# A change to a kernel

A Trainium2 kernel in Tile for eight cores. Each change is traced through the code before it is run; then its result is given, and at the end why.

## The inputs

From the reference program:

~~~python
kernel_name = 'mk_seq_preln_d1_jaxref_r8_f2b9a6'
_drawn_inputs = setup_float32
def setup_float32(seed: int=0):
    np.random.seed(seed)
    _w = jnp.asarray
    def _L0_attn_setup():
        import jax, jax.numpy as jnp
        import numpy as np
        D_MODEL = 256
        N_HEADS = 16
        N_KV = 4
        GROUP = N_HEADS // N_KV
        D_K = D_MODEL // N_HEADS
        D_V = D_MODEL // N_KV
        THETA = 10000.0
        Q_DIM = N_HEADS * D_K
        K_DIM = N_KV * D_K
        V_DIM = N_KV * D_V
        def _apply_rope(t, sin, cos):
            half = t.shape[-1] // 2
            x1, x2 = (t[..., :half], t[..., half:])
            rot = jnp.concatenate([-x2, x1], axis=-1)
            return t * cos + rot * sin
        key = jax.random.key(0)
        k1, k2, k3 = jax.random.split(key, 3)
        x = jax.random.normal(k1, (2, 256, D_MODEL), dtype=jnp.float32)
        W_attn = jax.random.normal(k2, (D_MODEL, Q_DIM + K_DIM + V_DIM), dtype=jnp.float32) * 0.02
        W_out = jax.random.normal(k3, (N_HEADS * D_V, D_MODEL), dtype=jnp.float32) * 0.02
        b_out = jnp.zeros((D_MODEL,), dtype=jnp.float32)
        return {'x': x, 'W_attn': W_attn, 'W_out': W_out, 'b_out': b_out}
    _L0_attn_in = _L0_attn_setup()
    def _L0_ffn_setup():
        import jax, jax.numpy as jnp
        import numpy as np
        EPS = 1e-08
        def _quantize(w):
            gamma = jnp.mean(jnp.abs(w))
            return jnp.clip(jnp.round(w / (gamma + EPS)), -1.0, 1.0)
        def _bitlinear(x, w):
            return jnp.matmul(x, _quantize(w).T)
        key = jax.random.key(0)
        k1, k2, k3, k4 = jax.random.split(key, 4)
        d, h = (256, 704)
        x = jax.random.normal(k1, (4, 256, d), dtype=jnp.float32)
        w1 = jax.random.normal(k2, (h, d), dtype=jnp.float32)
        w2 = jax.random.normal(k3, (h, d), dtype=jnp.float32)
        w3 = jax.random.normal(k4, (d, h), dtype=jnp.float32)
        return {'x': x, 'w1': w1, 'w2': w2, 'w3': w3}
    _L0_ffn_in = _L0_ffn_setup()
    _d = {'L0_attn_x': _L0_attn_in['x'], 'L0_attn_W_attn': _L0_attn_in['W_attn'], 'L0_attn_W_out': _L0_attn_in['W_out'], 'L0_attn_b_out': _L0_attn_in['b_out'], 'L0_ffn_w1': _L0_ffn_in['w1'], 'L0_ffn_w2': _L0_ffn_in['w2'], 'L0_ffn_w3': _L0_ffn_in['w3']}
    _x0 = _d['L0_attn_x']
    _d['L0_attn_x'] = jax.random.normal(jax.random.fold_in(jax.random.key(0), 1), (1, 2048, 256), dtype=_x0.dtype)
    del _x0
    return _d
def setup_float32(seed=0):
    import zlib
    import numpy as np
    out = dict(_drawn_inputs(seed))
    spreads = {'L0_attn_b_out': (0.0, 0.304)}
    factors = {'L0_attn_W_attn': 6.77, 'L0_attn_W_out': 7.555}
    for name, (base, spread) in spreads.items():
        noise = np.random.default_rng([zlib.crc32(name.encode()), seed]).standard_normal(out[name].shape)
        drawn = base * np.exp(spread * noise) if base else spread * noise
        out[name] = jnp.asarray(drawn.astype(out[name].dtype))
    for name, factor in factors.items():
        out[name] = (out[name] * factor).astype(out[name].dtype)
    return out
def setup_inputs():
    return {k: jnp.asarray(v).astype(jnp.bfloat16) for k, v in setup_float32(0).items()}
~~~

## The kernel

This version passes the check below. Parts that the changes do not touch are left out, as marked.

~~~python
from collections import deque
import numpy as np
import concourse.bass as bass
from concourse import mybir
F32 = mybir.dt.float32
BF16 = mybir.dt.bfloat16
F16 = mybir.dt.float16
ALU = mybir.AluOpType
ACTF = mybir.ActivationFunctionType
ENG = mybir.EngineType
D = 256
NH = 16
NG = 4
L = 2048
HID = 704
# ... lines 16 to 24 stand in the diff
        "L0_attn_x": (None, CORES, None),
        "L0_ffn_w1": (CORES, None),
        "L0_ffn_w2": (CORES, None),
        "L0_ffn_w3": (CORES, None),
    }
def _rope_table():
    inv = 1.0 / 10000.0 ** (np.arange(0, 16, 2, dtype=np.float32) / np.float32(16))
    fr = np.arange(L, dtype=np.float32)[:, None] * inv[None, :].astype(np.float32)
    s, c = np.sin(fr), np.cos(fr)
    return np.concatenate([c, c, -s, s], axis=1).astype(np.float32)
# ... lines 35 to 41 stand in the diff
    vf = cp.tile([128, 16, 4, 65], BF16, name="e_vf")
    identf = cp.tile([128, 128], F32, name="e_identf")
    xv = xall[:].rearrange("p r (t d) -> p (r t) d", t=2)
    rope_n = rope_d[:, :].rearrange("(n p) c -> p n c", p=128)
    out_n = out[0].rearrange("(n p) d -> p n d", p=128)
    nc.vector.tensor_copy(out=identf[:], in_=identh[:])
    nc.vector.memset(vf[:, :, :, 64:65], 1.0)
    def norm(src, name):
        st = ex.tile([128, 6], F32, name="e_st")
        mv = ex.tile([128, 2], F32, name="e_mv")
        ve = ex.tile([128, 1], F32, name="e_ve")
        rs = ex.tile([128, 1], F32, name="e_rs")
        xn = ex.tile([128, D], F16, name="e_xn")
        nc.vector.bn_stats(out=st[:], in_=src)
        nc.vector.bn_aggr(out=mv[:], in_=st[:])
        nc.vector.tensor_scalar(out=ve[:], in0=mv[:, 1:2], scalar1=1e-5, scalar2=None, op0=ALU.add)
        nc.gpsimd.tensor_tensor(out=rs[:], in0=ve[:], in1=nhalf[:], op=ALU.pow)
        nc.vector.tensor_scalar(
            out=xn[:], in0=src, scalar1=mv[:, 0:1], scalar2=rs[:], op0=ALU.subtract, op1=ALU.mult
        )
        p = psA.tile([128, 2, 128], F16, name="e_xT", tag="m")
        for k in range(2):
            nc.tensor.transpose(p[:, k], xn[:, k * 128 : (k + 1) * 128], identh[:])
        xT = ex.tile([128, 2, 128], F16, name="e_xTs")
        nc.vector.tensor_copy(out=xT[:], in_=p[:])
        return xT
    def load(n):
        x = ex.tile([128, D], BF16, name="e_x")
        nc.vector.tensor_copy(out=x[:], in_=xv[:, bass.ds(n, 1)].rearrange("p n d -> p (n d)"))
        rope = ex.tile([128, 32], F32, name="e_rope")
        nc.sync.dma_start(out=rope[:], in_=rope_n[:, bass.ds(n, 1)].rearrange("p n c -> p (n c)"))
        return x, rope
    def rotate(dst, src, rope):
        tmp = ex.tile([128, 4, 16], F32, name="e_tmp")
# ... lines 76 to 79 left out
        nc.vector.tensor_tensor(out=dst[:, :, 0:16], in0=src, in1=cosb, op=ALU.mult)
        nc.vector.tensor_tensor(out=tmp[:, :, 0:8], in0=src[:, :, 8:16], in1=s0, op=ALU.mult)
        nc.vector.tensor_tensor(out=tmp[:, :, 8:16], in0=src[:, :, 0:8], in1=s1, op=ALU.mult)
        nc.vector.tensor_tensor(out=dst[:, :, 0:16], in0=dst[:, :, 0:16], in1=tmp[:], op=ALU.add)
    with tc.For_i(0, 16, 1) as n:
        x, rope = load(n)
        xT = norm(x[:], "k")
        pk = psA.tile([128, 512], F32, name="e_pk", tag="acc0")
        for k in range(2):
            nc.tensor.matmul(pk[:, 0:320], xT[:, k], wa[:, k, 256:576], start=k == 0, stop=k == 1)
        kr = ex.tile([128, 4, 32], F32, name="e_kr")
        rotate(kr, pk[:, 0:64].rearrange("p (g d) -> p g d", d=16), rope)
        pt = psA.tile([128, 128], F32, name="e_kTp", tag="acc1")
        nc.tensor.transpose(pt[:], kr[:].rearrange("p g c -> p (g c)"), identf[:])
        nc.vector.tensor_copy(out=kT[:, bass.ds(n * 128, 128)], in_=pt[:])
        nc.vector.tensor_copy(
            out=vf[:, bass.ds(n, 1), :, 0:64].rearrange("p n g e -> p (n g) e"),
            in_=pk[:, 64:320].rearrange("p (g e) -> p g e", e=64),
        )
    with tc.For_i(0, 16, 1) as n:
        x, rope = load(n)
        xT = norm(x[:], "q")
        pq = psA.tile([128, 512], F32, name="e_pq", tag="acc0")
        for k in range(2):
            nc.tensor.matmul(pq[:, 0:256], xT[:, k], wa[:, k, 0:256], start=k == 0, stop=k == 1)
        qh = pq[:, 0:256].rearrange("p (g j d) -> p j g d", g=4, j=4)
        qT = ex.tile([128, 4, 128], F32, name="e_qT")
        for j in range(4):
            qr = ex.tile([128, 4, 32], F32, name="e_qr")
            rotate(qr, qh[:, j], rope)
            pt = psA.tile([128, 128], F32, name="e_qTp", tag="acc1")
            nc.tensor.transpose(pt[:], qr[:].rearrange("p g c -> p (g c)"), identf[:])
            nc.vector.tensor_copy(out=qT[:, j], in_=pt[:])
        ctx = ex.tile([128, NH, 64], BF16, name="e_ctx")
        for h in range(NH):
# ... lines 115 to 128 stand in the diff
            nc.vector.tensor_scalar(out=nm[:], in0=nm[:], scalar1=-0.25, scalar2=None, op0=ALU.mult)
            p = ex.tile([128, L], BF16, name="e_p")
# ... lines 131 to 137 stand in the diff
                )
            pT = ex.tile([128, 16, 128], BF16, name="e_pT")
            for b in range(2):
                pp = psA.tile([128, 8, 128], BF16, name="e_pTp", tag=f"acc{b}")
# ... lines 142 to 148 stand in the diff
            nc.vector.reciprocal(out=rl[:], in_=acc[:, 64:65])
            nc.vector.tensor_scalar(out=ctx[:, h], in0=acc[:, 0:64], scalar1=rl[:], scalar2=None, op0=ALU.mult)
        cp_ = psA.tile([128, 8, 128], BF16, name="e_cT", tag="m")
        for b in range(8):
# ... lines 153 to 159 stand in the diff
        nc.vector.tensor_tensor(out=y[:], in0=po[:, 0:256], in1=x[:], op=ALU.add)
        nc.vector.tensor_tensor(out=y[:], in0=y[:], in1=bo[:], op=ALU.add)
        yT = norm(y[:], "y")
        hid = ex.tile([128, HB, 128], F16, name="e_hid")
        for b in range(HB):
            pf = psA.tile([128, 2, 128], F32, name="e_pf", tag="acc0")
            for u, wq in enumerate((w1q, w2q)):
                for k in range(2):
                    nc.tensor.matmul(
                        pf[:, u], wq[:, k, b * 128 : b * 128 + 128], yT[:, k], start=k == 0, stop=k == 1
                    )
            th = ex.tile([128, 128], F32, name="e_th")
            nc.scalar.activation(out=th[:], in_=pf[:, 0], func=ACTF.Tanh, scale=0.5)
            nc.vector.scalar_tensor_tensor(
                out=hid[:, b], in0=th[:], scalar=1.0, in1=pf[:, 1], op0=ALU.add, op1=ALU.mult
            )
        p3 = psA.tile([128, 512], F32, name="e_p3", tag="acc1")
        for b in range(HB):
            nc.tensor.matmul(p3[:, 0:256], hid[:, b], w3q[:, b], start=b == 0, stop=b == HB - 1)
        o = ex.tile([128, D], BF16, name="e_o")
        nc.vector.scalar_tensor_tensor(
            out=o[:], in0=p3[:, 0:256], scalar=0.5, in1=y[:], op0=ALU.mult, op1=ALU.add
        )
        nc.sync.dma_start(out=out_n[:, bass.ds(n, 1)].rearrange("p n d -> p (n d)"), in_=o[:])
def kernel(tc, ins, outs):
# ... lines 185 to 189 left out
    rope_d = nc.inline_tensor(_rope_table(), name="rope_tab")
    id_d = nc.inline_tensor(np.eye(128, dtype=np.float16), name="ident_tab")
    pid_s = nc.sync.partition_id()
    pid_v = nc.vector.partition_id()
    slots = [None] + [nc.vector.snap((pid_v + i) % 8) for i in range(1, 8)]
    with (
        tc.sbuf_pool(name="const", bufs=1) as cp,
# ... lines 197 to 203 stand in the diff
        wa = cp.tile([128, 2, 576], BF16, name="wa")
        rope = cp.tile([128, 2, 32], F32, name="rope")
        ident = cp.tile([128, 128], BF16, name="ident")
        identh = cp.tile([128, 128], F16, name="identh")
        zero = cp.tile([128, 512], BF16, name="zero")
        wo = cp.tile([128, 8, D], BF16, name="wo")
        bo = cp.tile([128, D], BF16, name="bo")
# ... lines 211 to 213 left out
        w2s = cp.tile([88, D], BF16, name="w2s")
        w3s = cp.tile([32, HID], BF16, name="w3s")
        xb = cp.tile([128, 2, D], F32, name="xb")
        nhalf = cp.tile([128, 1], F32, name="nhalf")
# ... lines 218 to 230 stand in the diff
        okx = cp.tile([128, 2], F32, name="okx")
        fsend = cp.tile([128, 2], F32, name="fsend")
        frecv = cp.tile([128, 8, 2], F32, name="frecv")
        flag = cp.tile([128, 1], mybir.dt.int32, name="flag")
        own_p = {}
        wsend = cp.tile([128, 552], BF16, name="wsend")
        wrecv = cp.tile([128, 8, 552], BF16, name="wrecv")
        w1q = cp.tile([128, 2, HB * 128], BF16, name="w1q")
        w2q = cp.tile([128, 2, HB * 128], BF16, name="w2q")
        w3q = cp.tile([128, HB, D], BF16, name="w3q")
        cT = [cp.tile([128, 8, 128], BF16, name=f"cT{t}") for t in range(2)]
# ... lines 242 to 244 left out
        nc.scalar.dma_start(out=identh[:], in_=id_d[:, :])
        nc.sync.dma_start(out=x_sb[1][:], in_=x_d[128:256, :])
        nc.scalar.dma_start(out=wa[:], in_=wa_d[:, :].rearrange("(k p) n -> p k n", p=128))
        nc.sync.dma_start(
            out=rope[:],
            in_=rope_d[:, :].rearrange("(r t p) c -> p r t c", p=128, t=2)[:, bass.ds(pid_s, 1)].rearrange("p r t c -> p (r t) c"),
# ... lines 251 to 254 left out
        nc.sync.dma_start(out=bo[:], in_=bo_d[:].unsqueeze(0).to_broadcast([128, D]))
        nc.sync.dma_start(out=bo1[:], in_=bo_d[:].unsqueeze(0))
        nc.sync.dma_start(out=wo[:], in_=wo_d[:, :].rearrange("(b p) n -> p b n", p=128))
        rot = [[cp.tile([128, 640], F16, name=f"rot{t}{n}") for n in range(2)] for t in range(2)]
        cc_ctx = tc.collective(
            replica_groups=[list(range(8))],
            shared_outs=[recv[0][:], recv[1][:], wrecv[:], resr[0][:], resr[1][:], xall[:], frecv[:]],
            sems=10,
        )
        with cc_ctx as cc, tc.manual_schedule(engines={ENG.PE, ENG.Activation, ENG.DVE, ENG.Pool}):
            for n in range(2):
                nc.gpsimd.memset(rot[0][n][:].bitcast(F32), 0.0)
            for g in range(4):
                nc.gpsimd.memset(kz[0][g][:].bitcast(F32), 0.0)
            for g in range(4):
                nc.gpsimd.memset(kz[1][g][:].bitcast(F32), 0.0)
            nc.vector.memset(zero[:], 0.0)
            nc.vector.memset(nhalf[:], -0.5)
            nc.scalar.activation(out=wk.tile([128, 1], F32, name="warm")[:], in_=nhalf[:], func=ACTF.Exp)
            nc.vector.memset(onesf[:], 1.0)
            nc.vector.memset(ones1[:], 1.0)
            for t in range(2):
                nc.vector.memset(vc[t][:, :, :, 64:65], 1.0)
            def bcast(dst, src, k):
                inc = cc.remote_dma_broadcast_einops(
# ... lines 280 to 289 stand in the diff
                nc.gpsimd.tensor_tensor(out=dst[:], in0=ve[:], in1=nhalf[:], op=ALU.pow)
            def layernorm_stats(src):
                st = wk.tile([128, 6], F32, name="st")
                mv = wk.tile([128, 2], F32, name="mv")
                rs = wk.tile([128, 1], F32, name="rs")
                nc.vector.bn_stats(out=st[:], in_=src)
                nc.vector.bn_aggr(out=mv[:], in_=st[:])
# ... lines 297 to 307 stand in the diff
                for k in range(2):
                    wq = wa[:, k, 0:256].rearrange("p (g j d) -> p j g d", g=4, j=4)
                    pqq = pq[:, 0:256].rearrange("p (j g d) -> p j g d", g=4, j=4)
                    nc.tensor.matmul(pqq, xT[:, k], wq, start=k == 0, stop=False, skip_group_check=True)
                    nc.tensor.matmul(
                        pq[:, 256:320], xT[:, k], wa[:, k, 256:320], start=False, stop=k == 1, skip_group_check=True
# ... lines 314 to 320 stand in the diff
            def rope_part(t, pq, lo, hi, ops=(0, 1, 2)):
                n = hi - lo
                rs = rs_x[t]
                qv = pq[:, 16 * lo : 16 * hi].rearrange("p (h c) -> p h c", c=16)
# ... lines 325 to 331 left out
                    (t2v[:, :, 0:8], qv[:, :, 8:16], s0),
                    (t2v[:, :, 8:16], qv[:, :, 0:8], s1),
                )
                for o in ops:
# ... lines 336 to 342 stand in the diff
                for g in range(4):
                    pr = slice(32 * g, 32 * g + 32)
# ... lines 345 to 351 stand in the diff
                    halves = [one[:, 256 * u : 256 * u + 256] for u in range(2)]
                for j in range(4):
                    for n in range(2):
                        nc.tensor.matmul(
                            halves[j // 2][:, (j % 2) * 128 : (j % 2 + 1) * 128],
                            rot[t][n][:, 128 * j : 128 * j + 128],
                            identh[:],
# ... lines 359 to 361 left out
                if t == 0:
                    for u in range(2):
                        nc.scalar.copy(out=qT[0][:, 256 * u : 256 * u + 256], in_=halves[u])
                else:
# ... lines 366 to 389 stand in the diff
                    if n not in sel:
                        continue
                    nc.vector.tensor_reduce(
# ... lines 393 to 399 stand in the diff
                        nc.tensor.transpose(p[:, o : o + 88], w[:, k * 128 : (k + 1) * 128], ident[0:88, 0:88])
                for b in range(HB):
                    m = min(128, HID - b * 128)
                    o = 352 + b * 32
                    nc.tensor.transpose(p[0:m, o : o + 32], w3s[:, b * 128 : b * 128 + m], ident[0:32, 0:32])
# ... lines 405 to 407 left out
            def weights_quant():
                tot = wk.tile([128, 3], F32, name="tot")
                nc.vector.tensor_reduce(
                    out=tot[:],
                    in_=wrecv[:, :, 544:550].bitcast(F32).rearrange("p r c -> p c r"),
                    axis=mybir.AxisListType.X,
# ... lines 414 to 416 left out
                pg = psA.tile([128, 512], F32, name="pg", tag="m")
# ... lines 418 to 425 left out
                def quant(dst, src, n):
                    shape = [128] + list(src.shape[1:])
# ... lines 428 to 430 left out
                    for nm, sc, op in (("pos", th, ALU.is_gt), ("neg", nth, ALU.is_lt)):
                        buf = cp.tile([128, 8, 88], BF16, name=f"{nm}{nq[0]}")
                        v = buf[:].rearrange("p a b -> p (a b)")[:, 0:sz].rearrange("p (a b) -> p a b", b=shape[2])
                        nc.vector.tensor_scalar(out=v, in0=src, scalar1=sc[:, n : n + 1], scalar2=None, op0=op)
                        parts.append(v)
                    nc.gpsimd.tensor_tensor(out=dst, in0=parts[0], in1=parts[1], op=ALU.subtract)
                for n, dst in enumerate((w1q, w2q)):
                    for k in range(2):
                        o = n * 176 + k * 88
                        quant(dst[:, k, 0:HID].rearrange("p (r i) -> p r i", i=88), wrecv[:, :, o : o + 88], n)
                        yield
                for b in range(HB):
                    o = 352 + b * 32
# ... lines 444 to 485 stand in the diff
                        p[:, off + j * 128 : off + (j + 1) * 128],
                        vc[t][:, i, g, :],
                        start=first and j == 0,
                        stop=last,
                        skip_group_check=True,
# ... lines 491 to 500 stand in the diff
                    lo = wk.tile([128, 1], F32, name="oklo")
                    hi = wk.tile([128, 1], F32, name="okhi")
                    nc.gpsimd.tensor_scalar(out=lo[:], in0=rs_x[t][:], scalar1=1e-3, scalar2=None, op0=ALU.is_ge)
                    nc.gpsimd.tensor_scalar(out=hi[:], in0=rs_x[t][:], scalar1=315.9, scalar2=None, op0=ALU.is_le)
                    nc.gpsimd.tensor_tensor(out=okx[:, t : t + 1], in0=lo[:], in1=hi[:], op=ALU.mult)
                bcast(xall[:], xs[:].rearrange("p t d -> p (t d)"), 5)
# ... lines 507 to 516 left out
            def recv_flag():
                tot = wk.tile([128, 1], F32, name="ftot")
                nc.vector.tensor_reduce(
# ... lines 520 to 526 stand in the diff
                    out=flag[:], in0=pf[:, 0:1], scalar1=FLAG_OK - 0.5, scalar2=None, op0=ALU.is_lt
                )
            def group_ep(ph, g, tail=False):
                av = accs[ph, g][:, 0:260].rearrange("p (h e) -> p h e", e=65)
# ... lines 531 to 533 left out
                for u in range(2):
                    nc.vector.tensor_tensor(
                        out=ctx[u][:],
                        in0=av[:, 2 * u : 2 * u + 2, 0:64],
                        in1=rl[:, 2 * u : 2 * u + 2].unsqueeze(2).to_broadcast([128, 2, 64]),
                        op=ALU.mult,
# ... lines 540 to 550 stand in the diff
                if tail:
                    cts = [wk.tile([128, 128], BF16, name=f"cts{u}")[:] for u in range(2)]
                    nc.scalar.copy(out=cts[0], in_=pTs[0])
                    nc.vector.tensor_copy(out=cts[1], in_=pTs[1])
                    next(held[0])
                else:
                    nc.vector.tensor_copy(out=cT[ph][:, 2 * g : 2 * g + 2], in_=pT[:])
                if tail:
# ... lines 559 to 575 stand in the diff
                        yield 132
                        yield
                for u in range(2):
                    nc.tensor.matmul(
                        po_t[ph][:, 0:256],
                        lhs[u],
                        wo[:, 2 * g + u],
                        start=first and u == 0 and ph == 0,
                        stop=g == 3 and u == 1,
                        skip_group_check=True,
                    )
                    yield 132
                if g == 3 and ph == 0:
                    work.append(ffn(ph))
            def ffn(ph, tail=False):
                if tail:
                    y = po_t[ph][:, 0:256]
                else:
                    y_sb = wk.tile([128, D], F32, name="y")
                    y = y_sb[:]
                    nc.vector.tensor_tensor(out=y, in0=po_t[ph][:, 0:256], in1=xb[:, ph], op=ALU.add)
# ... lines 597 to 600 left out
                nc.vector.tensor_scalar(out=dg[:], in0=ident[:], scalar1=rs[:], scalar2=None, op0=ALU.mult)
                if tail:
                    y_sb = wk.tile([128, D], F32, name="y")
                    nc.scalar.copy(out=y_sb[:], in_=y)
# ... lines 605 to 616 stand in the diff
                    nc.tensor.matmul(py[:, k], yc[:, k * 128 : (k + 1) * 128], dg[:], start=True, stop=True)
                yT = wk.tile([128, 2, 128], F16, name="yTs")
                nc.vector.tensor_copy(out=yT[:], in_=py)
                yield 132
                yield
# ... lines 622 to 629 stand in the diff
                        for u in range(2):
                            b = 2 * pr + u
                            for k in range(2):
                                nc.tensor.matmul(
                                    pf[:, 2 * n + u], wq[:, k, b * 128 : b * 128 + 128], yT[:, k], start=k == 0, stop=k == 1
# ... lines 635 to 640 left out
                    elif pr == 2:
                        flag_steps = recv_flag()
                        next(flag_steps)
                    nc.scalar.activation(out=th[:], in_=pf[:, 0:2], func=ACTF.Tanh, scale=0.5)
                    nc.vector.scalar_tensor_tensor(
                        out=hid[:, 2 * pr : 2 * pr + 2], in0=th[:], scalar=1.0, in1=pf[:, 2:4], op0=ALU.add, op1=ALU.mult
                    )
                    yield
                held[ph] = ffn_out(ph, hid, y, flag_steps if tail else iter(()))
# ... lines 650 to 656 stand in the diff
                yield
                nc.vector.scalar_tensor_tensor(
                    out=res[ph][:], in0=p3[:, 0:256], scalar=0.5, in1=y, op0=ALU.mult, op1=ALU.add
# ... lines 660 to 662 left out
                dst = out[0].rearrange("(r t p) d -> p t r d", t=2, p=128)[:, ph]
                parts = ((0, 128, 3),) if ph == 0 else ((0, 32, 4), (32, 64, 7), (64, 96, 8), (96, 128, 9))
                for lo, hi, k in parts:
# ... lines 666 to 683 stand in the diff
                st = wk.tile([128, 6], F32, name="fst")
                mv = wk.tile([128, 2], F32, name="fmv")
                xc = wk.tile([128, D], F16, name="xc")
# ... lines 687 to 690 left out
                xcs.append(xc)
                if t == 0:
                    xT0 = front_T(0, xc)
# ... lines 694 to 721 stand in the diff
            bcast(recv[1][:], send[1][:], 1)
            weights_sums((0,))
            fill_qz(0)
            def after_q1():
                rot_q(1)
            def after_s3():
                weights_sums((1, 2))
                weights_send()
                own_v(0)
# ... lines 731 to 737 stand in the diff
                try:
                    return next(queue[0])
                except StopIteration:
# ... lines 741 to 785 stand in the diff
                advance(work)
            for _ in group_ep(1, 3, tail=True):
                pass
            for _ in ffn(1, tail=True):
                pass
# ... lines 791 to 797 stand in the diff
~~~

## The check

Each version is built for the chip and then run in the instruction-level simulator with its race detector on. The run must end, and the outputs must be finite and agree with the reference within bounds. A version can fail by a data race, a semaphore race, a deadlock, NaN or inf, wrong values, a read of memory that it has not written, or a refusal by the build. The simulator fills memory that was never written with NaN and refuses most reads of bytes that still belong to an earlier tile. Tile gives a tile its slot at its first write; tiles of one tag take their slots in the order in which the code first writes them, while other ready work may be reordered; a deadlock over slots is found when the kernel is built.

## Change 1, to the kernel above

~~~diff
--- before.py
+++ after.py
@@ -16,9 +16,8 @@
 NCORE = 8
 CORES = ("core_a", "core_b", "hbm")
 HB = 6
-GROUPS = [(ph, g) for ph in range(2) for g in (0, 2, 1, 3)]
-LEAD = 8
-SHIFTED = (4, 5, 6, 7)
+GROUPS = [(ph, g) for ph in range(2) for g in range(4)]
+CREDIT = 300
 FLAG_OK = 34.0 * 128 * NCORE
 def input_shard_spec():
     return {
@@ -35,7 +34,7 @@
 def _ap(view, offset, dims):
     return bass.AP(view.tensor, view.offset + offset, [list(view.ap[0])] + [list(d) for d in dims])
 def _exact_path(
-    tc, cp, ex, psS, psA, xall, wa, wo, bo, rope_d, ident, identh, nhalf, w1q, w2q, w3q, out
+    tc, cp, ex, psS3, psS2, psA, xall, wa, wo, bo, rope_d, ident, identh, nhalf, w1q, w2q, w3q, out
 ):
     nc = tc.nc
     kT = cp.tile([128, L], F32, name="e_kT")
@@ -115,14 +114,14 @@
             g, j = h // 4, h % 4
             pr = slice(32 * g, 32 * g + 16)
             mx = ex.tile([128, 2], F32, name="e_mx")
-            ss = [psS.tile([128, 2, 512], F32, name="S") for _ in range(2)]
+            ss = [psS3.tile([128, 3, 512], F32, name="S3")[:, 0:2], psS2.tile([128, 2, 512], F32, name="S2")[:]]
             for b in range(4):
                 nc.tensor.matmul(
                     ss[b // 2][:, b % 2], qT[pr, j], kT[pr, b * 512 : (b + 1) * 512], start=True, stop=True
                 )
             for b in range(2):
                 nc.vector.tensor_reduce(
-                    out=mx[:, b : b + 1], in_=ss[b][:].rearrange("p a c -> p (a c)"), axis=mybir.AxisListType.X, op=ALU.max
+                    out=mx[:, b : b + 1], in_=ss[b].rearrange("p a c -> p (a c)"), axis=mybir.AxisListType.X, op=ALU.max
                 )
             nm = ex.tile([128, 1], F32, name="e_nm")
             nc.vector.tensor_tensor(out=nm[:], in0=mx[:, 0:1], in1=mx[:, 1:2], op=ALU.max)
@@ -131,7 +130,7 @@
             for b in range(2):
                 nc.scalar.activation(
                     out=p[:, b * 1024 : (b + 1) * 1024],
-                    in_=ss[b][:].rearrange("p a c -> p (a c)"),
+                    in_=ss[b].rearrange("p a c -> p (a c)"),
                     func=ACTF.Exp,
                     scale=0.25,
                     bias=nm[:],
@@ -142,7 +141,7 @@
                 for u in range(8):
                     nc.tensor.transpose(pp[:, u], p[:, (8 * b + u) * 128 : (8 * b + u + 1) * 128], ident[:])
                 nc.vector.tensor_copy(out=pT[:, 8 * b : 8 * b + 8], in_=pp[:])
-            acc = psA.tile([128, 512], F32, name="e_acc", tag="acc2")
+            acc = psA.tile([128, 512], F32, name="e_acc", tag="m")
             for u in range(16):
                 nc.tensor.matmul(acc[:, 0:65], pT[:, u], vf[:, u, g, :], start=u == 0, stop=u == 15)
             rl = ex.tile([128, 1], F32, name="e_rl")
@@ -153,7 +152,7 @@
             nc.tensor.transpose(cp_[:, b], ctx[:, 2 * b : 2 * b + 2].rearrange("p h e -> p (h e)"), ident[:])
         cT = ex.tile([128, 8, 128], BF16, name="e_cTs")
         nc.vector.tensor_copy(out=cT[:], in_=cp_[:])
-        po = psA.tile([128, 512], F32, name="e_po", tag="acc2")
+        po = psA.tile([128, 512], F32, name="e_po", tag="acc1")
         for b in range(8):
             nc.tensor.matmul(po[:, 0:256], cT[:, b], wo[:, b], start=b == 0, stop=b == 7)
         y = ex.tile([128, D], F32, name="e_y")
@@ -197,7 +196,8 @@
         tc.sbuf_pool(name="pt", bufs=4) as ptp,
         tc.sbuf_pool(name="wk", bufs=2) as wk,
         tc.sbuf_pool(name="ex", bufs=1) as ex,
-        tc.psum_pool(name="psS", bufs=2) as psS,
+        tc.psum_pool(name="psS3", bufs=1) as psS3,
+        tc.psum_pool(name="psS2", bufs=1) as psS2,
         tc.psum_pool(name="psA", bufs=1) as psA,
     ):
         x_sb = [cp.tile([128, D], BF16, name=f"x_sb{t}") for t in range(2)]
@@ -218,13 +218,11 @@
         onesf = cp.tile([128, 128], F32, name="onesf")
         send = [cp.tile([128, 384], BF16, name=f"send{t}") for t in range(2)]
         recv = [cp.tile([128, 8, 384], BF16, name=f"recv{t}") for t in range(2)]
-        kc = [cp.tile([128, 8, 128], F16, name=f"kc{t}") for t in range(2)]
+        kc = cp.tile([128, 19, 128], F16, name="kc")
         vc = [cp.tile([128, 8, 4, 65], BF16, name=f"vc{t}") for t in range(2)]
-        qz = [[cp.tile([128, 512], F16, name=f"qz{t}{g}") for g in range(4)] for t in range(2)]
+        qz = [cp.tile([96, 4, 512], F16, name=f"qz{t}") for t in range(2)]
         qT = [cp.tile([128, 512], F16, name=f"qT{t}") for t in range(2)]
         kz = [[cp.tile([128, 128], F16, name=f"kz{t}{g}") for g in range(4)] for t in range(2)]
-        kcs = cp.tile([64, 8, 2, 128], F16, name="kcs")
-        qzs = cp.tile([64, 512], F16, name="qzs")
         xs = cp.tile([128, 2, D], BF16, name="xs")
         xall = cp.tile([128, 8, 2 * D], BF16, name="xall")
         rlall = cp.tile([128, 32], F32, name="rlall")
@@ -280,10 +278,13 @@
                     dst.bitcast(mybir.dt.uint16), src.bitcast(mybir.dt.uint16), remote_sem=cc.sems[k], repeat="R p f -> S p R f"
                 )
                 cc.wait_inc(cc.sems[k], inc, acquire=[dst])
-            def warm_pe(n):
-                w = psS.tile([128, 2, 512], F32, name="S")
+            def s_tile(k):
+                if k % 2 == 0:
+                    return psS3.tile([128, 3, 512], F32, name="S3")
+                return psS2.tile([128, 2, 512], F32, name="S2")
+            def warm_pe(n, w):
                 for _ in range(n):
-                    nc.tensor.matmul(w[:, 0], zero[:, 0:128], zero[:], start=True, stop=True, skip_group_check=True)
+                    nc.tensor.matmul(w, zero[:, 0:128], zero[:], start=True, stop=True, skip_group_check=True)
             def rstd(dst, mv):
                 ve = wk.tile([128, 1], F32, name="ve")
                 nc.vector.tensor_scalar(out=ve[:], in0=mv[:, 1:2], scalar1=1e-5, scalar2=None, op0=ALU.add)
@@ -297,11 +298,14 @@
                 rstd(rs, mv)
                 return mv, rs
             def front_T(t, xc):
-                p = psA.tile([128, 2, 128], F16, name="xT", tag=("m", "acc2")[t])
+                if t == 0:
+                    p = psA.tile([128, 2, 128], F16, name="xT", tag="m")[:]
+                else:
+                    p = frA[:, 2].bitcast(F16)[:, 0:256].rearrange("p (a b) -> p a b", b=128)
                 for k in range(2):
                     nc.tensor.transpose(p[:, k], xc[:, k * 128 : (k + 1) * 128], identh[:])
                 xT = wk.tile([128, 2, 128], F16, name="xTs")
-                (nc.vector.tensor_copy if t == 0 else nc.scalar.copy)(out=xT[:], in_=p[:])
+                (nc.vector.tensor_copy if t == 0 else nc.scalar.copy)(out=xT[:], in_=p)
                 return xT
             def front_q(t, xT):
                 pq = psA.tile([128, 512], F32, name="pq", tag="acc0")[:]
@@ -314,7 +318,7 @@
                     )
                 return pq
             def front_v(t, xT):
-                pv = psA.tile([128, 512], F32, name="pv", tag="acc1")[:]
+                pv = frA[:, 1] if t == 0 else psA.tile([128, 512], F32, name="pv", tag="acc1")[:]
                 for k in range(2):
                     nc.tensor.matmul(pv[:, 0:256], xT[:, k], wa[:, k, 320:576], start=k == 0, stop=k == 1)
                 return pv
@@ -336,7 +340,7 @@
                     dst, src, tab = table[o]
                     nc.vector.scalar_tensor_tensor(out=dst, in0=src, scalar=rs[:], in1=tab, op0=ALU.mult, op1=ALU.mult)
             def rot_k(t):
-                pk = psA.tile([128, 128], F32, name="pk", tag=("m", "acc2")[t])
+                pk = psA.tile([128, 128], F32, name="pk", tag=("m", "acc1")[t])
                 for n in range(2):
                     nc.tensor.matmul(pk[:], rot[t][n][:, 512:640], identh[:], start=n == 0, stop=n == 1)
                 nc.vector.tensor_copy(out=send[t][:, 0:128].bitcast(F16), in_=pk[:])
@@ -345,7 +349,7 @@
                     nc.vector.tensor_copy(out=kz[t][g][pr, :], in_=send[t][pr, 0:128].bitcast(F16))
             def rot_q(t):
                 if t == 0:
-                    big = psS.tile([128, 2, 512], F32, name="S")
+                    big = s_tile(1)
                     halves = [big[:, u, 0:256] for u in range(2)]
                 else:
                     one = psA.tile([128, 512], F32, name="pqt", tag="m")
@@ -366,24 +370,27 @@
                     nc.vector.tensor_copy(out=qT[1][:], in_=one[:])
             def fill_qz(t):
                 for g in range(4):
-                    pr = slice(32 * g, 32 * g + 32)
-                    nc.gpsimd.tensor_copy(out=qz[t][g][pr, :], in_=qT[t][pr, :])
+                    for q in range(3):
+                        nc.gpsimd.tensor_copy(out=qz[t][32 * q : 32 * q + 32, g], in_=qT[t][32 * g : 32 * g + 32, :])
             def own_v(t):
                 nc.vector.tensor_copy(
                     out=vc[t][:, 0, :, 0:64], in_=send[t][:, 128:384].rearrange("p (g e) -> p g e", e=64)
                 )
-            def compact():
+            def keys_in(g, ts=(0, 1)):
+                for t in ts:
+                    for i in range(1, 8):
+                        p = 14 * g + 7 * t + i - 1
+                        q = p % 3
+                        src = recv[t][32 * g : 32 * g + 32, bass.ds(slots[i], 1)].rearrange("p r f -> p (r f)")
+                        nc.vector.tensor_copy(
+                            out=kc[32 * q : 32 * q + 32, p // 3], in_=src[:, 0:128].bitcast(F16)
+                        )
+            def values_in(t):
                 for i in range(1, 8):
-                    for t in range(2):
-                        src = recv[t][:, bass.ds(slots[i], 1)].rearrange("p r f -> p (r f)")
-                        nc.vector.tensor_copy(out=kc[t][:, i], in_=src[:, 0:128].bitcast(F16))
-                        nc.vector.tensor_copy(
-                            out=vc[t][:, i, :, 0:64], in_=src[:, 128:384].rearrange("p (g e) -> p g e", e=64)
-                        )
-            def shift_side():
-                nc.gpsimd.tensor_copy(out=qzs[:], in_=qz[1][3][64:128, :])
-                for t in range(2):
-                    nc.gpsimd.tensor_copy(out=kcs[:, 4:8, t], in_=kc[t][64:128, 4:8])
+                    src = recv[t][:, bass.ds(slots[i], 1)].rearrange("p r f -> p (r f)")
+                    nc.vector.tensor_copy(
+                        out=vc[t][:, i, :, 0:64], in_=src[:, 128:384].rearrange("p (g e) -> p g e", e=64)
+                    )
             def weights_sums(sel):
                 sums = wsend[:, 544:550].bitcast(F32)
                 for n, (w, np_) in enumerate(((w1s, 88), (w2s, 88), (w3s, 32))):
@@ -393,7 +400,7 @@
                         out=sums[0:np_, n : n + 1], in_=w[:], axis=mybir.AxisListType.X, op=ALU.add, apply_absolute_value=True
                     )
             def weights_send():
-                p = psA.tile([128, 544], BF16, name="wT", tag="acc2")
+                p = psA.tile([128, 544], BF16, name="wT", tag="acc1")
                 for n, w in enumerate((w1s, w2s)):
                     for k in range(2):
                         o = n * 176 + k * 88
@@ -444,42 +451,37 @@
                     quant(w3q[:, b].rearrange("p (r i) -> p r i", i=32), wrecv[:, :, o : o + 32], 2)
                     if b % 2:
                         yield
-            def emit_S(item, split=False):
-                s = psS.tile([128, 2, 512], F32, name="S")
-                if item[0] == "own":
-                    _, ph, t, half = item
-                    w = 256 if split else 512
-                    for o in range(0, 512, w):
-                        for gg in range(2):
-                            nc.tensor.matmul(
-                                s[:, gg, o : o + w], kz[t][half + 2 * gg][:], qT[ph][:, o : o + w], start=True, stop=True
-                            )
-                else:
-                    sides = [h[1] // 2 for h in item[1]]
-                    if sides == [1, 1] and item[1][1][:2] == (1, 3) and item[1][1][3] in SHIFTED:
-                        for u, (ph, g, t, i) in enumerate(item[1]):
-                            if u == 0:
-                                nc.tensor.matmul(s[:, u], kc[t][64:128, i], qz[ph][g][64:128, :], start=True, stop=True)
-                            else:
-                                nc.tensor.matmul(s[:, u], kcs[:, i, t], qzs[:], start=True, stop=True)
-                        return s
-                    for u, (ph, g, t, i) in enumerate(item[1]):
-                        pr = slice(64 * sides[u], 64 * sides[u] + 64) if sides[0] != sides[1] else slice(0, 128)
-                        nc.tensor.matmul(s[:, u], kc[t][pr, i], qz[ph][g][pr, :], start=True, stop=True)
+            def emit_S(n, split=False):
+                s = s_tile(n)
+                for u, h in enumerate(items[n]):
+                    if h[0] == "own":
+                        _, ph, t, g = h
+                        w = 256 if split else 512
+                        for o in range(0, 512, w):
+                            nc.tensor.matmul(s[:, u, o : o + w], kz[t][g][:], qT[ph][:, o : o + w], start=True, stop=True)
+                    else:
+                        _, ph, g, t, i = h
+                        p = 14 * g + 7 * t + i - 1
+                        pr = slice(32 * (p % 3), 32 * (p % 3) + 32)
+                        nc.tensor.matmul(s[:, u], kc[pr, p // 3], qz[ph][pr, g], start=True, stop=True)
                 return s
-            def emit_exp(item, s):
-                if item[0] == "own":
-                    p = cp.tile([128, 1024], BF16, name="own_p%d%d%d" % item[1:])
-                    own_p[item[1:]] = p
-                else:
-                    p = ptp.tile([128, 1024], BF16, name="P")
-                nc.scalar.activation(out=p[:], in_=s[:].rearrange("p a b -> p (a b)"), func=ACTF.Exp, scale=0.25)
+            def emit_exp(n, s):
+                k = len(items[n])
+                if items[n][0][0] == "own":
+                    p = cp.tile([128, 512 * k], BF16, name=f"own_p{n}")
+                    for u, h in enumerate(items[n]):
+                        own_p[h[1:]] = p[:, 512 * u : 512 * u + 512]
+                else:
+                    p = ptp.tile([128, 1536], BF16, name="P")
+                nc.scalar.activation(
+                    out=p[:, 0 : 512 * k], in_=s[:, 0:k].rearrange("p a b -> p (a b)"), func=ACTF.Exp, scale=0.25
+                )
                 return p
             accs, own_done = {}, set()
             def pv4(ph, g, p, off, t, i, last=False):
                 first = (ph, g) not in accs
                 if first:
-                    accs[ph, g] = psA.tile([128, 512], F32, name="acc", tag=f"acc{GROUPS.index((ph, g)) % 3}")
+                    accs[ph, g] = psA.tile([128, 512], F32, name="acc", tag=f"acc{GROUPS.index((ph, g)) % 2}")
                 for j in range(4):
                     nc.tensor.matmul(
                         accs[ph, g][:, j * 65 : j * 65 + 65],
@@ -491,10 +493,10 @@
                     )
             def pv_own(ph, g):
                 for t in range(2):
-                    pv4(ph, g, own_p[ph, t, g % 2], (g // 2) * 512, t, 0)
+                    pv4(ph, g, own_p[ph, t, g], 0, t, 0)
                     yield 132
                 own_done.add((ph, g))
-            po_t, held = {}, {}
+            po_t, held, tails = {}, {}, []
             def send_x():
                 for t in range(2):
                     nc.gpsimd.tensor_copy(out=xs[:, t], in_=x_sb[t][:])
@@ -520,7 +522,7 @@
                     out=tot[:], in_=frecv[:].rearrange("p r c -> p (r c)"), axis=mybir.AxisListType.X, op=ALU.add
                 )
                 yield
-                pf = psA.tile([128, 512], F32, name="pflag", tag="acc0")
+                pf = tails[1][:, 0]
                 nc.tensor.matmul(pf[:, 0:1], onesf[:], tot[:], start=True, stop=True)
                 yield
                 nc.vector.tensor_scalar(
@@ -540,11 +542,11 @@
                     )
                 yield
                 if tail:
+                    tails.extend([s_tile(0), s_tile(1)])
                     next(held[0])
-                    big = psS.tile([128, 2, 512], F32, name="S")[:].rearrange("p a b -> p (a b)").bitcast(BF16)[:, 0:128]
-                    pTs = [big, psA.tile([128, 128], BF16, name="ctxT", tag="acc0")[:]]
-                else:
-                    pT = psA.tile([128, 2, 128], BF16, name="ctxT", tag=f"acc{GROUPS.index((ph, g)) % 3}")
+                    pTs = [tails[0][:, 1 + u].bitcast(BF16)[:, 0:128] for u in range(2)]
+                else:
+                    pT = psA.tile([128, 2, 128], BF16, name="ctxT", tag=f"acc{GROUPS.index((ph, g)) % 2}")
                     pTs = [pT[:, 0], pT[:, 1]]
                 for u in range(2):
                     nc.tensor.transpose(pTs[u], ctx[u][:].rearrange("p h e -> p (h e)"), ident[:])
@@ -559,17 +561,12 @@
                     yield from out_proj(ph, g, cts)
                 else:
                     yield 132
-                    lhs = {gg: [cT[ph][:, 2 * gg + u] for u in range(2)] for gg in (0, g)}
-                    if ph == 0:
-                        work.append(out_proj(ph, g, lhs[g]))
-                    else:
-                        for gg in {0: (), 2: (0, 2), 1: (1,)}[g]:
-                            urgent.append(out_proj(ph, gg, lhs[gg]))
+                    work.append(out_proj(ph, g, [cT[ph][:, 2 * g + u] for u in range(2)]))
             def out_proj(ph, g, lhs):
                 yield
                 first = g == 0
                 if first:
-                    po_t[ph] = psA.tile([128, 512], F32, name="po", tag=("m", "acc2")[ph])
+                    po_t[ph] = psA.tile([128, 512], F32, name="po", tag="m")
                     if ph == 1:
                         nc.tensor.matmul(po_t[ph][:, 0:256], ident[:], x_sb[ph][:], start=True, stop=False, skip_group_check=True)
                         nc.vector.tensor_tensor(out=po_t[ph][:, 0:256], in0=po_t[ph][:, 0:256], in1=bo[:], op=ALU.add)
@@ -605,12 +602,12 @@
                     y = y_sb[:]
                     next(held[0], None)
                     send_flag()
-                    warm_pe(4)
+                    warm_pe(4, tails[1][:, 0])
                 yield
                 yield
                 yield
                 if tail:
-                    py = psS.tile([128, 2, 512], F32, name="S")[:, 0].rearrange("p (a b) -> p a b", b=128)[:, 0:2]
+                    py = tails[1][:, 1].rearrange("p (a b) -> p a b", b=128)[:, 0:2]
                 else:
                     py = psA.tile([128, 2, 128], F32, name="yT", tag="m")[:]
                 for k in range(2):
@@ -622,8 +619,7 @@
                 hid = wk.tile([128, HB, 128], F16, name="hid")
                 for pr in range(3):
                     if tail and pr == 2:
-                        big = psS.tile([128, 2, 512], F32, name="S")
-                        pf = big[:, 0].rearrange("p (a b) -> p a b", b=128)
+                        pf = tails[0][:, 1].rearrange("p (a b) -> p a b", b=128)
                     else:
                         pf = psA.tile([128, 4, 128], F32, name="pf", tag=("acc0", "acc1")[pr] if tail else "m")[:]
                     for n, wq in enumerate((w1q, w2q)):
@@ -650,7 +646,7 @@
                 if tail:
                     yield from held[ph]
             def ffn_out(ph, hid, y, after):
-                p3 = psA.tile([128, 512], F32, name="p3", tag="m")[:]
+                p3 = tails[0][:, (0, 2)[ph]]
                 for b in range(HB):
                     nc.tensor.matmul(p3[:, 0:256], hid[:, b], w3q[:, b], start=b == 0, stop=b == HB - 1)
                 next(after, None)
@@ -666,18 +662,15 @@
                     bcast(resr[ph][lo:hi], res[ph][lo:hi], k)
                 for lo, hi, k in parts:
                     (nc.scalar if lo % 64 else nc.sync).dma_start(out=dst[lo:hi], in_=resr[ph][lo:hi])
-            items = [("own", ph, t, h) for ph in range(2) for t in range(2) for h in range(2)]
-            streams = [
-                [(ph, g, t, i) for ph in range(2) for g in side for i in range(1, 8) for t in range(2)]
-                for side in ((0, 1), (2, 3))
-            ]
-            order = streams[0][:LEAD]
-            for u, v in zip(streams[0][LEAD:], streams[1]):
-                order += [u, v]
-            order += streams[1][len(streams[0]) - LEAD :]
-            items += [("rem", order[2 * n : 2 * n + 2]) for n in range(len(order) // 2)]
+            halves = [("own", ph, t, g) for ph in range(2) for t in range(2) for g in range(4)]
+            halves += [("rem", ph, g, t, i) for ph, g in GROUPS for t in range(2) for i in range(1, 8)]
+            items, at = [], 0
+            for size in [1, 2] + [3, 2] * 25:
+                items.append(halves[at : at + size])
+                at += size
             ss, ps = {}, {}
-            warm_pe(6)
+            frA = s_tile(0)
+            warm_pe(6, frA[:, 0])
             rs_x = [cp.tile([128, 1], F32, name=f"frs{t}") for t in range(2)]
             xcs = []
             for t in range(2):
@@ -694,28 +687,25 @@
             nc.gpsimd.tensor_copy(out=ident[:], in_=identh[:])
             for n in range(2):
                 nc.gpsimd.memset(rot[1][n][:].bitcast(F32), 0.0)
-            for t in range(2):
-                for g in range(4):
-                    nc.gpsimd.memset(qz[t][g][:].bitcast(F32), 0.0)
             nc.gpsimd.memset(wsend[:].bitcast(F32), 0.0)
             for wq in (w1q, w2q):
                 nc.gpsimd.memset(wq[:, :, HID : HB * 128], 0.0)
-            warm_pe(1)
+            warm_pe(1, frA[:, 0])
             pq0 = front_q(0, xT0)
             xT1 = front_T(1, xcs[1])
             pv0 = front_v(0, xT0)
             rope_part(0, pq0, 0, 20)
             nc.scalar.activation(out=send[0][:, 128:384], in_=pv0[:, 0:256], func=ACTF.Copy, scale=rs_x[0][:])
-            warm_pe(2)
+            warm_pe(2, frA[:, 0])
             rot_k(0)
             rot_q(0)
             bcast(recv[0][:], send[0][:], 0)
             pq1 = front_q(1, xT1)
             pv1 = front_v(1, xT1)
             nc.scalar.activation(out=send[1][:, 128:384], in_=pv1[:, 0:256], func=ACTF.Copy, scale=rs_x[1][:])
-            ss[0] = emit_S(items[0], split=True)
+            ss[0] = emit_S(0, split=True)
             rope_part(1, pq1, 16, 20)
-            ss[1] = emit_S(items[1])
+            ss[1] = emit_S(1)
             rope_part(1, pq1, 0, 16, ops=(0,))
             rot_k(1)
             rope_part(1, pq1, 0, 16, ops=(1, 2))
@@ -731,7 +721,9 @@
                 own_v(1)
                 nc.gpsimd.tensor_tensor(out=xb[:, 0], in0=x_sb[0][:], in1=bo[:], op=ALU.add)
                 fill_qz(1)
-                compact()
+                for t in range(2):
+                    keys_in(0, (t,))
+                    values_in(t)
             work, urgent = deque(), deque()
             credit = [0]
             def advance(queue):
@@ -741,45 +733,48 @@
                     queue.popleft()
                     return 0
             def step():
-                credit[0] = min(credit[0] + 300, 400)
+                credit[0] = min(credit[0] + CREDIT, 400)
+                before = credit[0]
                 for queue in (urgent, work):
                     while queue and credit[0] > 0:
                         cost = advance(queue)
                         if cost is None:
                             break
                         credit[0] -= cost
+                return before - credit[0]
             for n, it in enumerate(items):
-                ps[n] = emit_exp(it, ss.pop(n))
+                ps[n] = emit_exp(n, ss.pop(n))
+                if n + 2 < len(items):
+                    ss[n + 2] = emit_S(n + 2)
                 if n == 1:
                     after_q1()
-                if n + 2 < len(items):
-                    ss[n + 2] = emit_S(items[n + 2])
-                if n == 1:
                     after_s3()
                 if n == 5:
                     urgent.append(pv_own(0, 0))
-                if n == 6:
-                    urgent.append(pv_own(0, 2))
+                if n in (6, 9, 12):
+                    keys_in((n - 3) // 3)
                 if n == 9:
                     send_x()
-                if n == 20:
-                    shift_side()
-                if n == 12:
+                if n == 15:
                     work.append(weights_quant())
-                if it[0] == "rem":
+                if it[0][0] == "rem":
                     p = ps.pop(n)
-                    for u, (ph, g, t, i) in enumerate(it[1]):
+                    for u, (_, ph, g, t, i) in enumerate(it):
                         while (ph, g) not in own_done:
                             advance(urgent)
                         end = (t, i) == (1, 7)
                         pv4(ph, g, p, u * 512, t, i, last=end)
                         k = GROUPS.index((ph, g))
-                        if (t, i) == (1, 6) and k < 6:
-                            urgent.append(pv_own(*GROUPS[k + 2]))
+                        if (t, i) == (1, 4) and k < 7:
+                            urgent.append(pv_own(*GROUPS[k + 1]))
                         if end and k < 7:
                             urgent.append(group_ep(ph, g))
                 if n >= 5:
-                    step()
+                    done = step()
+                    if it[0][0] == "rem" and done < 200 and n < len(items) - 2:
+                        nc.tensor.matmul(
+                            accs[ph, g][:, 260:512], zero[:, 0:128], zero[:, 0:252], start=False, stop=False, skip_group_check=True
+                        )
             while urgent:
                 advance(urgent)
             while work:
@@ -791,7 +786,7 @@
         unsafe = nc.values_load(flag[0:1, 0:1], min_val=0, max_val=1)
         with tc.If(unsafe != 0, preferred_fallthrough_block=False):
             env = dict(
-                cp=cp, ex=ex, psS=psS, psA=psA, xall=xall, wa=wa, wo=wo, bo=bo, rope_d=rope_d, ident=ident,
+                cp=cp, ex=ex, psS3=psS3, psS2=psS2, psA=psA, xall=xall, wa=wa, wo=wo, bo=bo, rope_d=rope_d, ident=ident,
                 identh=identh, nhalf=nhalf, w1q=w1q, w2q=w2q, w3q=w3q, out=out,
             )
             _exact_path(tc, **env)
~~~

### Trace

1. Hunks in order.
- Constants: `GROUPS` becomes (ph, g) with g = 0, 1, 2, 3; `LEAD` and `SHIFTED` go; `CREDIT = 300`.
- `_exact_path`: scores use `S3[:, 0:2]` and `S2`; `e_acc` moves to tag `m`, `e_po` to `acc1`.
- Pools: `psS` (2 x 2 banks) becomes `psS3` (3 banks) and `psS2` (2 banks).
- Buffers: `kc` becomes one [128, 19, 128] tile; `qz[t]` becomes [96, 4, 512]; `kcs` and `qzs` go.
- `s_tile`, `warm_pe(n, w)`, and the front's use of `frA` banks 0, 1, 2.
- Tags: `pk` of t = 1 and `wT` move from `acc2` to `acc1`.
- `keys_in` and `values_in` replace `compact`; `shift_side` goes, and `fill_qz` is rewritten.
- `emit_S` and `emit_exp` take the index of an item, which is now a list of halves; `own_p` is keyed (ph, t, g); `P` is 1536 wide.
- Accumulators use tag `k % 2`; `tails` holds the two final score tiles; `po` of both phases has tag `m`; `p3` moves into `tails[0]`.
- All of `out_proj` goes through `work`.
- Items are cut in sizes 1, 2, then 3, 2 repeated. Memsets of `qz` go.
- Main loop: `weights_quant` moves from n == 12 to n == 15; a zero matmul into `accs[...][:, 260:512]` is added.

2. Banks. `psS3` 3 + `psS2` 2 + tags `m`, `acc0`, `acc1` 3 = 8, the PSUM total the Trainium skill's PSUM page gives. No printed `acc2` remains. SBUF: `kc` grows 768 B, `kcs` and `qzs` give back 5120 B, `P` grows 4 x 1024 = 4096 B, and `qz` and the own tiles keep their sums. The net is -256 B.

3. Items by hand. Halves: 16 own + 8 x 14 = 112 remote = 128. Sizes 1 + 2 + 25 x 5 = 128, so 52 items. Even indices from 2 hold 3 and go to `S3`; odd ones hold 2 and go to `S2`; item 0 holds 1. Items 0 to 6 sum to 1+2+3+2+3+2+3 = 16, so own and remote never mix and remote starts at n = 7.

4. Are `kc` and `qz` written before they are read? Position p = 14g + 7t + i - 1 runs 0 to 55; p // 3 reaches 18, inside 19. `keys_in` and `emit_S` use the same p and the same 32-row slice. Group 0 keys come at n = 1, and item 7 is emitted at n = 5. Groups 1, 2, 3 come at n = 6, 9, 12; group 1 first appears in item 12, emitted at n = 10. `fill_qz` writes all 96 rows and four g, so the removed memsets are not missed. Both operands start at 0, 32 or 64, legal row positions, and halves in different row tiles write different banks of `s`. This closes.

5. Own scores. `emit_S(2)` at n = 0 reads `kz[1]`, written by `rot_k(1)` before the loop. `emit_S(4)` at n = 2 reads `qT[1]`, written by `after_q1` at n = 1. `emit_S(3)`, now ahead of `after_q1`, is phase 0 only. Closed by the order `for ph ... for t ... for g`.

6. `frA` holds the only `S3` slot until `emit_S(0)`. Its users are `warm_pe(2, frA[:, 0])`, the `pv0` activation and the `xT1` copy, all printed before `ss[0] = emit_S(0, split=True)`. `rot_q(0)` uses `S2` before `emit_S(1)`. These slots turn over in order.

7. The zero matmul. The group's first product has `start=first and j == 0`, which clears the bank's bits; zeros then go into columns 260 to 511, unused by `av`. Could it write after `ctxT` took that slot? When the item's last half ends the group, `step()` advances `group_ep` only to its first `yield`, which returns None and breaks; `ctxT` is written one step later. The accumulator is still live, so this closes.

8. Tag `m` is now shared, among others, by `pg` (`weights_quant`), `po_t[0]`, `yT`, `pf` and `po_t[1]`, with one slot. `po_t[0]` lives from `out_proj(0, 0)` until `ffn(0)` reads it. Is `pg` still written before it? In the old order, group (0, 0) takes 8 lead halves and then every second one, so it ends in the tenth remote item, n = 17, well after `weights_quant` joins `work` at n = 12. The queue is first in, first out, so `pg` came first there.

9. The new order. Remote halves by item: 7 has 0-1, 8 has 2-4, 9 has 5-6, 10 has 7-9, 11 has 10-11, 12 has 12-14. Half 13 is (0, 0, 1, 7), so group (0, 0) ends at n = 12.
- n = 11: half 10 is (1, 4); `pv_own(0, 1)` is appended. Credit 400 pays 132 + 132 and it finishes, leaving 136.
- n = 12: `urgent.append(group_ep(0, 0))`; credit 400; the generator stops at its bare `yield`.
- n = 13: it resumes, writes and copies `ctxT`, yields 132, then runs `work.append(out_proj(ph, g, ...))` and ends. The same `step()` turns to `work` and advances `out_proj` to its opening `yield`.
- n = 14: `po_t[ph] = psA.tile([128, 512], F32, name="po", tag="m")` and both matmuls of (0, 0) are issued, 264 of 400 credit.
- n = 15: `work.append(weights_quant())`, whose code reaches `pg = psA.tile([128, 512], F32, name="pg", tag="m")`.

10. Could left-out lines reverse this? Lines 531 to 533 must define `rl` and `ctx`. One extra `yield` there would only put `out_proj` into `work` at n = 14, still ahead of the append at n = 15. The lines between `pg` and `quant` are left out; `pg` matters once something writes it. It has no use except as the matmul output that yields the thresholds `th` and `nth`.

11. What happens at `pg`? Its first write needs the slot of `po_t[0]`. That tile still has accesses to come: `out_proj(0, 1)`, `(0, 2)` and `(0, 3)` write `po_t[0][:, 0:256]`, and `ffn(0)` reads it. Group (0, 1) ends at half 27, in item 18, so none of these can precede n = 15. PE is under `tc.manual_schedule`, so its stream keeps the written order: `pg`'s matmul stands ahead of the later `po_t[0]` matmuls. `pg` waits for the release, and the release waits for instructions behind `pg`. The cycle depends on no timing.

12. The rest, briefly. Phase 1's `po` on `m` comes after `ffn(0)` if `work` keeps its pace, and `p3` waits for `tails` through `held[0]`. Accumulator tags alternate: `acc` of k-1, its `ctxT`, then `acc` of k+1, in the order of `urgent`. No second fault shows.

13. Weighing. The reordered groups finish (0, 0) at n = 12, while the quantiser was moved later, to n = 15; together these put `po` into the single `m` slot before `pg`. This is certain on every schedule and is met at build, before any value exists. The forecast is a deadlock over the slot of tag `m`.

Verdict before the run: it deadlocks (chance of passing: 5 in 100).

### Result

The version deadlocked.

~~~text
concourse.bass_interp.DeadlockException: Deadlock detected!
Tile pg_700 (needed by I-701, InstMatmult from kernel.py::425) is waiting for a slot of tag 'm' of pool 'psA' (bufs=1); all of that tag's slots are held by po_654.
If the tiles on a line above must be live at the same time, raise bufs= for their tag or give some of them another tag.
Core 0, ins I-705, InstMatmult from kernel.py::466 deadlocked waiting for instruction I-701, InstMatmult from kernel.py::425 to start in instruction I-705
Core 0, ins I-706, InstMatmult from kernel.py::466 deadlocked waiting for instruction I-705, InstMatmult from kernel.py::466 to start in instruction I-706
Core 0, ins I-707, InstMatmult from kernel.py::486 deadlocked waiting for instruction I-706, InstMatmult from kernel.py::466 to start in instruction I-707
Core 0, ins I-708, InstMatmult from kernel.py::486 deadlocked waiting for instruction I-707, InstMatmult from kernel.py::486 to start in instruction I-708
Core 0, ins I-709, InstMatmult from kernel.py::486 deadlocked waiting for instruction I-707, InstMatmult from kernel.py::486 to start in instruction I-709
Core 0, ins I-711, InstMatmult from kernel.py::486 deadlocked waiting for instruction I-707, InstMatmult from kernels/tile_own_a
~~~

## Trying a fix

Steps 9 to 11 found this fault: `pg_700` is refused the one slot of tag `m` held by `po_654`. With tag `m` kept for both and `work` first in, first out, the quantiser must join `work` before `out_proj(0, 0)`. Restoring its start to n == 12 supplies that order with the new groups and tags kept.

~~~diff
--- before.py
+++ after.py
@@ -756,5 +756,5 @@
                 if n == 9:
                     send_x()
-                if n == 15:
+                if n == 12:
                     work.append(weights_quant())
                 if it[0][0] == "rem":
~~~

`out_proj(0, 0)` joins `work` at n = 13 at the earliest, so the first-in, first-out queue finishes the quantiser first. The risk is backlog: `out_proj(0, 3)` must append `ffn(0)` before phase 1's first projection arrives. The quantiser likely ends near n = 22; group (0, 3) ends at n = 29 and (1, 0) at n = 34, which leaves room. A second fault hidden behind the build failure remains possible. Chance of passing: 86 in 100.

The patched version passed the check.

The run confirms, in the simulator and not on a chip, that with the start at n == 12 the build gets past the slot and the values agree. The patch cures the fault and gives up the later start at n == 15. The estimate that the quantiser ends near n = 22 leaned on left-out lines, where further yields may stand; the run does not measure it.

## Why change 1 failed

The rule that decides is the message's: a tile waits until a slot of its tag is free, and pool `psA` has one slot per tag. Under `tc.manual_schedule` PE keeps the written order, so a tile whose release stands behind its rival's first write never makes room. Before the change, interleaved streams ended group (0, 0) at n = 17, after `weights_quant` had joined the queue at n = 12, and that kept the order safe.

On a chip. The build stops while the instructions are being ordered, so no program exists and nothing reaches a chip.

The trace in hindsight. The forecast was right, by the right cause; steps 8 to 11 decided it. Recounted: 128 halves, 52 items, remote from item 7, group (0, 0) ending at n = 12, eight banks, net -256 B. One detail of step 1 is false: not all of `out_proj` goes through `work`, since the last group's runs by `yield from out_proj(ph, g, cts)`; the verdict does not turn on it. Step 6 lists the users of `frA` incompletely: `warm_pe(6, frA[:, 0])`, `warm_pe(1, frA[:, 0])` and the PE writes to banks 1 and 2 use it too, all printed before `emit_S(0)`, so its conclusion stands. Steps 9 and 10 rested partly on unprinted lines inside `group_ep` and `weights_quant`; the result bears out that `po` came before `pg`, not the exact trips. The trace named no second fault, and the patched version differs only in where the quantiser is appended, so the doubts of steps 4 to 7 and 12 are settled for the simulator.

To carry over. When a change reorders work so that one user of a tag may come earlier or another later, work out which tiles are written first, and whether, once all of the tag's slots are taken, the last use of a tile that holds one can come before the waiting tile's first write.
